# A change to a kernel

A Trainium2 kernel in raw Bass. Each change is traced through the code before it is run; then its result is given, and at the end why.

## The inputs

The reference program's inputs, by name, type and shape:

~~~text
x: float32 [4, 512, 128]
ctx_1024: float32 [4, 32, 128]
mask_BxS2_bk0: bool [4, 32]
mask_BxSxS2_if1: int32 [4, 512, 32]
g_xattn: float32 [4]
g_ffn: float32 [4]
L0_xattn_Wq: float32 [128, 128]
L0_xattn_bq: float32 [128]
L0_xattn_Wk: float32 [128, 128]
L0_xattn_bk: float32 [128]
L0_xattn_Wv: float32 [128, 128]
L0_xattn_bv: float32 [128]
L0_xattn_Wo: float32 [128, 128]
L0_xattn_bo: float32 [128]
L0_ffn_weight: float32 [128, 128]
L0_ffn_bias: float32 [128]
L0_ffn_delta_w: float32 [128, 4]
L0_ffn_delta_act: float32 [1]
L1_xattn_Wq: float32 [128, 128]
L1_xattn_bq: float32 [128]
L1_xattn_Wk: float32 [128, 128]
L1_xattn_bk: float32 [128]
L1_xattn_Wv: float32 [128, 128]
L1_xattn_bv: float32 [128]
L1_xattn_Wo: float32 [128, 128]
L1_xattn_bo: float32 [128]
L1_ffn_Wr: float32 [128, 8]
L1_ffn_br: float32 [8]
L1_ffn_W1: float32 [8, 128, 512]
L1_ffn_b1: float32 [8, 512]
L1_ffn_g1: float32 [8, 512]
L1_ffn_be1: float32 [8, 512]
L1_ffn_W2: float32 [8, 512, 128]
L1_ffn_b2: float32 [8, 128]
L1_ffn_g2: float32 [8, 128]
L1_ffn_be2: float32 [8, 128]
L2_xattn_ln1_g: float32 [128]
L2_xattn_ln1_b: float32 [128]
L2_xattn_ln2_g: float32 [128]
L2_xattn_ln2_b: float32 [128]
L2_xattn_Wq: float32 [128, 1024]
L2_xattn_Wkv: float32 [128, 2048]
L2_xattn_Wo: float32 [1024, 128]
L2_ffn_w_ln1: float32 [128]
L2_ffn_Wq: float32 [128, 1024]
L2_ffn_Wkva: float32 [128, 48]
L2_ffn_Wkvb: float32 [16, 512]
L2_ffn_Wo: float32 [1024, 128]
L2_ffn_w_ln2: float32 [128]
L2_ffn_Wgate: float32 [128, 8]
L2_ffn_expert_bias: float32 [8]
L2_ffn_Wg: float32 [8, 128, 64]
L2_ffn_Wu: float32 [8, 128, 64]
L2_ffn_Wd: float32 [8, 64, 128]
L2_ffn_sWg: float32 [1, 128, 64]
L2_ffn_sWu: float32 [1, 128, 64]
L2_ffn_sWd: float32 [1, 64, 128]
L3_xattn_rms_scale: float32 [128]
L3_xattn_q_w: float32 [4, 128, 32]
L3_xattn_kv_w: float32 [2, 1, 128, 32]
L3_xattn_out_w: float32 [4, 32, 128]
L3_ffn_gate_w: float32 [64, 128]
L3_ffn_gate_bias: float32 [64]
L3_ffn_eg_w: float32 [64, 64, 128]
L3_ffn_eu_w: float32 [64, 64, 128]
L3_ffn_ed_w: float32 [64, 128, 64]
L3_ffn_sg_w: float32 [128, 128]
L3_ffn_su_w: float32 [128, 128]
L3_ffn_sd_w: float32 [128, 128]
~~~

## The kernel

This version passes the check below. Parts that the changes do not touch are left out, as marked.

~~~python
import concourse.bass as bass
from concourse import mybir
from collections import namedtuple
from contextlib import ExitStack
import numpy as np
FP32 = mybir.dt.float32
BF16 = mybir.dt.bfloat16
I32 = mybir.dt.int32
ALU = mybir.AluOpType
ACT = mybir.ActivationFunctionType
AX = mybir.AxisListType
P = 128
B, S, D = 4, 512, 128
T = S // P
K = 32
NK2 = S + K
E8 = 8
F1 = 512
FC = F1 // P
H1, HD1 = 16, 8
H2, HD2 = 16, 64
PAIRS = H2 * HD2 // P
LAT, ROPE, NOPE = 16, 32, 32
# ... lines 24 to 35 left out
def record(**fields):
    return namedtuple("Record", fields)(**fields)
def flamingo_kernel(nc, a, out):
    with ExitStack() as ctx:
        sem_sets = ({}, {})
        def sems(parity, *names):
            for n in names:
                if n not in sem_sets[parity]:
                    sem_sets[parity][n] = ctx.enter_context(nc.semaphore(f"{n}_{'even' if parity == 0 else 'odd'}"))
            return record(**{n: sem_sets[parity][n] for n in names})
# ... lines 46 to 50 left out
        def sb(name, shape, dt=FP32):
            return ctx.enter_context(nc.sbuf_tensor(name, shape, dt))
        psum = ctx.enter_context(nc.psum_tensor("psum", [P, 8 * 512], FP32))
        def bank(i, n=1):
            return psum[:, 512 * i:512 * (i + n)]
        def chained(eng, sem, start=0):
            count = [start]
            def link(instruction):
                count[0] += 1
                instruction.then_inc(sem, 1)
                eng.wait_ge(sem, count[0])
            return link
        loads = []
# ... lines 64 to 72 left out
        def part(region, offset, shape):
            n = int(np.prod(shape[1:]))
            v = region[0:shape[0], offset:offset + n]
            if len(shape) == 3:
                v = v.rearrange("p (a b) -> p a b", a=shape[1])
            if len(shape) == 4:
                v = v.rearrange("p (a b c) -> p a b c", a=shape[1], b=shape[2])
            return v
# ... lines 81 to 86 left out
        region_c = sb("region_c", [P, T * H2 * HD2])
        ident = resident("ident", [P, P], a["c_ident"])
        causal = resident("causal", [P, P], a["c_causal"])
# ... lines 90 to 133 left out
        wq2 = resident("wq2", [P, H2 * HD2], a["L2_xattn_Wq"])
        wkv2 = resident("wkv2", [P, 2 * H2 * HD2], a["L2_xattn_Wkv"])
        wo2 = resident("wo2", [P, PAIRS, D], a["L2_xattn_Wo"].rearrange("(c p) d -> p c d", p=P))
        wl1 = column("wl1", "L2_ffn_w_ln1")
        wl2 = column("wl2", "L2_ffn_w_ln2")
# ... lines 139 to 148 stand in the diff
        wg2 = resident("wg2", [P, E8, 64], a["L2_ffn_Wg"].rearrange("e c i -> c e i"))
        wu2 = resident("wu2", [P, E8, 64], a["L2_ffn_Wu"].rearrange("e c i -> c e i"))
        wd2 = resident("wd2", [P, 4, D], a["L2_ffn_Wd"].rearrange("(c e) i d -> (e i) c d", e=2))
        sgu2 = sb("w_sgu2", [P, 2, 64])
        loads.append((sgu2[:, 0, :], a["L2_ffn_sWg"].rearrange("e c i -> (e c) i")))
        loads.append((sgu2[:, 1, :], a["L2_ffn_sWu"].rearrange("e c i -> (e c) i")))
# ... lines 155 to 168 left out
        pick = sb("pick", [3 * E8, E8, P], BF16)
        wq0s = sb("wq0s", [P, 1])
        bq1s = sb("bq1s", [P, 1])
# ... lines 172 to 185 stand in the diff
        wk3b = sb("wk3b", [P, H3, HD3])
        wv3 = sb("wv3", [P, H3, HD3])
        x = sb("x", [P, T, D])
        mask1 = sb("mask1", [P, T, K], I32)
        mask0 = sb("mask0", [P, K], I32)
# ... lines 191 to 200 stand in the diff
        vo0 = sb("vo0", [K, D])
        kt1 = sb("kt1", [P, K])
# ... lines 203 to 212 left out
        rstd = sb("rstd", [P, T])
# ... lines 214 to 217 left out
        qt = sb("qt", [P, S])
        big = part(region_c, 0, [P, T, 512])
        probs = part(region_c, T * 512, [P, T, 512])
        pt = sb("pt", [P, 2, 512])
        red = sb("red", [P, T * H1])
        red2 = sb("red2", [P, T * H1])
        qtt = part(region_b, 0, [P, PAIRS, S])
# ... lines 225 to 237 stand in the diff
        lg = sb("lg", [P, T, E3])
        lge = sb("lge", [P, T, E3])
# ... lines 240 to 242 left out
        hsb = part(region_b, 0, [P, 2, 512])
        hn = part(region_b, 1024, [P, 2, 512])
        htb = part(region_b, 2048, [P, 2, 512])
# ... lines 246 to 256 stand in the diff
            n = xb.shape[1]
            wide = [P, n, 32]
            w = record(a=work[0], b=work[1])
            link(nc.vector.tensor_reduce(amax, xb, AX.X, ALU.max, apply_absolute_value=True))
# ... lines 261 to 264 left out
            link(nc.vector.reciprocal(amax, scale))
            link(nc.vector.tensor_tensor(w.a, xb, over(amax, 2, wide), ALU.mult))
            link(nc.vector.tensor_scalar(w.a, w.a, -FP4_MAX, FP4_MAX, ALU.max, ALU.min))
            link(nc.vector.tensor_scalar(w.b.bitcast(I32), w.a.bitcast(I32), EXP_BITS, None, ALU.bitwise_and))
            link(nc.vector.tensor_scalar(w.b, w.b, 1.0, ROUND_MAGIC, ALU.max, ALU.mult))
# ... lines 270 to 275 stand in the diff
        big_r2 = big[:, 1, 0:P].rearrange("p (g k) -> p g k", k=32)
        with nc.Block() as block:
            n_loads = len(loads)
            @block.sync
            def _(sp):
                sp.wait_ge(s.zeroed, 1)
                for dst, src in loads:
                    sp.dma_start(dst, src).then_inc(s.loaded, 16)
                sp.wait_ge(s.rows, 1)
                for j in range(3):
                    sp.dma_start(b1_rows[E8 * j:E8 * (j + 1), :], b1_parts[:, j, :]).then_inc(s.rows, 16)
                sp.wait_ge(s.rows, 49)
# ... lines 288 to 291 left out
            def _(act):
# ... lines 293 to 298 left out
                link(nc.scalar.activation(exp2_a[:, :], exp2_a[:, :], ACT.Exp, scale=0.5 * LN2))
# ... lines 300 to 302 left out
                for j in range(LAT):
                    pass
                link(nc.scalar.activation(mqa[:, :, 32:48],
# ... lines 306 to 312 stand in the diff
            @block.tensor
            def _(pe):
# ... lines 315 to 324 stand in the diff
                for e in range(E8):
                    for c in range(FC):
# ... lines 327 to 331 left out
                nc.tensor.transpose(bank(2)[:, 0:P], big[:, 0, 0:P], ident[:, :]).then_inc(s.wq_ready, 1)
            @block.gpsimd
            def _(pool):
                nc.gpsimd.memset(mkvb[:, :, :, :], 0.0).then_inc(s.zeroed, 1)
# ... lines 336 to 350 left out
                link(nc.gpsimd.tensor_tensor(resid, resid, b1_parts[:, 1, :], ALU.subtract))
                nc.gpsimd.tensor_copy(b1_parts[:, 2, :], resid).then_inc(s.rows, 1)
            @block.vector
            def _(dve):
                nc.vector.memset(mqa[:, :, :], 0.0).then_inc(s.dve, 1)
                nc.vector.memset(mqb[:, :, :], 0.0).then_inc(s.dve, 1)
# ... lines 357 to 362 stand in the diff
                dve.wait_ge(s.act, 4)
                link(fp4_quantise(link, fw0[:, :, :], 4, exp2_w[:, :], (big_r, big_r2), red[:, 0:4], red2[:, 0:4]))
# ... lines 365 to 378 left out
                half = HD3 // 2
# ... lines 380 to 397 left out
        NORM = ("stat", "mv", "rstd", "xn", "xt", "xnt")
# ... lines 399 to 404 left out
        def norm_rstd(pool, s, second_eps=None):
# ... lines 406 to 408 left out
            if second_eps is None:
                nc.gpsimd.tensor_tensor(rstd[:, :], rtmp[:, :], neg_half[:, :], ALU.pow).then_inc(s.rstd, 1)
# ... lines 411 to 416 left out
            nc.gpsimd.tensor_tensor(rstd2[:, :], rtmp[:, :], rstd[:, :], ALU.mult).then_inc(s.rstd, 1)
            return 7
        def norm_apply(dve, s, steps, scale, dst, sem):
            dve.wait_ge(s.rstd, steps)
# ... lines 421 to 428 left out
        def softmax_vector(dve, link, s, psum_view, cap, g, j=0, stage=None):
            sc = big[:, j, 0:g * K].rearrange("p (g k) -> p g k", k=K)
            ex = probs[:, j, 0:g * K].rearrange("p (g k) -> p g k", k=K)
            mx, rs = red[:, g * j:g * j + g], red2[:, g * j:g * j + g]
            if stage in (None, 0):
                link(nc.vector.tensor_tensor(sc, psum_view, cap, ALU.min))
                link(nc.vector.tensor_reduce(mx, sc, AX.X, ALU.max))
                nc.vector.tensor_tensor(sc, sc, over(mx, 2, [P, g, K]), ALU.subtract).then_inc(s.shifted, 1)
            if stage in (None, 1):
# ... lines 438 to 440 left out
                nc.vector.tensor_tensor(ex, ex, over(rs, 2, [P, g, K]), ALU.mult).then_inc(s.p, 1)
        def softmax_exp(act, s, g, j=0):
            act.wait_ge(s.shifted, j + 1)
            nc.scalar.activation(probs[:, j, 0:g * K], big[:, j, 0:g * K], ACT.Exp).then_inc(s.exp, 1)
        def top2_vector(dve, link, s, logits, bias):
# ... lines 446 to 455 left out
            link(nc.vector.tensor_reduce(gsum[:, :], c8, AX.X, ALU.add))
            link(nc.vector.reciprocal(gsum[:, :], gsum[:, :]))
            nc.vector.tensor_tensor(c8, c8, over(gsum[:, :], 2, wide), ALU.mult).then_inc(s.comb, 1)
        c0 = sems(1, "loaded", "proj", "kv", "blk", "vo", "cstat", "cn", "ct", "cact", "cdve", "cpool", "cap", "capchain", "kvx")
        a0 = sems(0, *NORM, "q", "qt", "sc", "shifted", "exp", "p", "pt", "pts", "y", "dve")
        f0 = sems(1, *NORM, "quant", "dve", "y")
# ... lines 462 to 469 stand in the diff
        def context_block(b):
            s = c0
            with nc.Block() as block:
# ... lines 473 to 483 left out
                def _(pe):
# ... lines 485 to 490 left out
                    nc.tensor.transpose(bank(3)[:, K:2 * K], ctx_n[:, 1, :], ident[0:K, 0:K]).then_inc(s.ct, 1)
# ... lines 492 to 508 left out
                def _(act):
                    for j, (dst, bias) in enumerate(((kt0, bk0), (vt0, bv0), (kt1, bk1), (vt1, bv1))):
                        act.wait_ge(s.proj, 4)
                        nc.scalar.activation(dst[:, :], bank(0)[:, K * j:K * j + K], ACT.Identity,
                                             bias=bias[:, 0:1]).then_inc(s.kv, 1)
                    act.wait_ge(s.ct, 1)
                    nc.scalar.activation(ctx_nt[:, :], bank(3)[:, 0:K], ACT.Copy).then_inc(s.cact, 1)
# ... lines 516 to 518 left out
                    nc.scalar.activation(vt3[:, :], bank(6)[:, 0:K], ACT.Copy).then_inc(s.cact, 1)
# ... lines 520 to 522 left out
                    nc.scalar.activation(vo3[:, :], bank(4)[:, 0:P], ACT.Copy).then_inc(s.cact, 1)
                @block.gpsimd
                def _(pool):
# ... lines 526 to 533 left out
                    for dst, src in ((kblk1, kt1), (vblk1, vt1)):
                        nc.gpsimd.tensor_tensor(dst[:, :, :], over(src[:, :], 1, [P, H1, K]),
                                                over(hmask1[:, :], 2, [P, H1, K]), ALU.mult).then_inc(s.blk, 1)
# ... lines 537 to 567 left out
        def small_attention(s, layer, rstd_eps, heads, scale):
# ... lines 569 to 571 left out
            with nc.Block() as block:
# ... lines 573 to 612 left out
                def _(pe):
# ... lines 614 to 622 left out
                    keys = kt0[:, :] if layer == 0 else kblk3[:, :, :].rearrange("p h k -> p (h k)")
                    for t in range(T):
                        mm = nc.tensor.matmul(bank(3)[:, width * t:width * (t + 1)], qt[:, P * t:P * (t + 1)],
                                              keys, start=True, stop=True)
# ... lines 627 to 675 left out
        def attention_1():
            s = a1
            with nc.Block() as block:
# ... lines 679 to 719 left out
                def _(pe):
# ... lines 721 to 732 left out
                    for t in range(T):
# ... lines 734 to 739 left out
                        mm.then_inc(s.pt, 1)
# ... lines 741 to 747 left out
        def moe_1():
            s = f1
            n_items = E8 * T
            with nc.Block() as block:
# ... lines 752 to 756 left out
                def _(pool):
# ... lines 758 to 768 left out
                    def rows(e):
# ... lines 770 to 776 left out
                        nc.gpsimd.tensor_tensor(acc[:, :, :], acc[:, :, :], y, ALU.add).then_inc(s.acc, 1)
                        pool.wait_ge(s.acc, e + 1)
                    for i in range(n_items):
                        hidden(i)
                        if i % T == T - 1 and i >= T:
                            rows(i // T - 1)
                    rows(E8 - 1)
                @block.scalar
                def _(act):
                    act.wait_ge(s.xt, 1)
                    nc.scalar.activation(xnt[:, :], bank(0), ACT.Copy).then_inc(s.xnt, 1)
# ... lines 788 to 794 stand in the diff
                            act.wait_ge(s.hn, i - 1)
                        nc.scalar.activation(hsb[:, i % 2, :], bank(1 + i % 2), ACT.Relu).then_inc(s.relu, 1)
                    def copy_hidden(i):
# ... lines 798 to 800 left out
                        nc.scalar.activation(htb[:, i % 2, :], bank(3 + i % 2), ACT.Copy).then_inc(s.hts, 1)
# ... lines 802 to 814 left out
                def _(dve):
# ... lines 816 to 821 left out
                    nc.vector.tensor_copy(acc[:, :, :], bank(6).rearrange("p (t d) -> p t d", t=T)).then_inc(s.be, 1)
# ... lines 823 to 833 left out
                    def rows_bias(e):
                        dve.wait_ge(s.y, T * (e + 1))
                        if e >= 2:
                            dve.wait_ge(s.acc, e - 1)
                        nc.vector.tensor_tensor(ysb[:, e % 2, :, :], bank(5 + e % 2).rearrange("p (t d) -> p t d", t=T),
                                                over(bias2[:, D * e:D * e + D], 1, [P, T, D]), ALU.add).then_inc(s.yb, 1)
# ... lines 840 to 865 left out
                    dve.wait_ge(s.acc, E8)
# ... lines 867 to 869 left out
                def _(pe):
# ... lines 871 to 876 left out
                    def gate_rows():
# ... lines 878 to 881 left out
                        pe.wait_ge(s.gts, 1)
# ... lines 883 to 894 left out
                    def turn(i):
                        pe.wait_ge(s.hn, i + 1)
                        if i >= 2:
                            pe.wait_ge(s.hts, i - 1)
                        for c in range(FC):
                            mm = nc.tensor.transpose(bank(3 + i % 2)[:, P * c:P * (c + 1)],
                                                     hn[:, i % 2, P * c:P * (c + 1)], ident[:, :])
                        mm.then_inc(s.ht, 1)
# ... lines 903 to 915 left out
                    for i in range(n_items + 3):
                        if i < n_items:
                            hidden(i)
                        if 2 <= i <= n_items + 1:
                            turn(i - 2)
# ... lines 921 to 948 stand in the diff
                        mm = nc.tensor.matmul(s_bank(i)[:, n - P:n], ident_h[:, :], causal_h[:, :],
                                              start=False, stop=True, skip_group_check=True)
                    if n > 512:
# ... lines 952 to 1080 stand in the diff
            @block.vector
            def _(dve):
                nc.vector.tensor_copy(ident_h[:, :], ident[:, :])
                nc.vector.tensor_copy(causal_h[:, :], causal[:, :])
# ... lines 1085 to 1096 stand in the diff
                jobs.append(("q", c, 0, S))
                jobs.append(("k", c, 0, S))
            jobs_kc = PAIRS
            with nc.Block() as block:
                @block.sync
                def _(sp):
# ... lines 1103 to 1109 stand in the diff
                    pe.wait_ge(s.xnt, 1)
                    for c in range(PAIRS):
                        mm = nc.tensor.matmul(bank(6)[:, K * c:K * (c + 1)], wkv2[:, P * c:P * (c + 1)], kvt[:, S:NK2],
                                              start=True, stop=True)
                    mm.then_inc(s.pq, 1)
                    for n, (kind, c, lo, hi) in enumerate(jobs):
                        w = wq2 if kind == "q" else wkv2
                        if n >= 4:
                            pe.wait_ge(s.ev_act, n // 2 - 1) if n % 2 == 0 else pe.wait_ge(s.ev_dve, n // 2)
                        nc.tensor.matmul(bank(n % 4), w[:, P * c:P * (c + 1)], kvt[:, 0:S], start=True,
                                         stop=True).then_inc(s.pq, 1)
                    for n in range(10):
                        k, half = n // 2, n % 2
                        rows = P if k < 4 else K
                        if n >= 2:
                            pe.wait_ge(s.vq, n - 1)
                        nc.tensor.matmul(bank(4 + n % 2)[0:rows, :], kvt[:, P * k:P * k + rows],
                                         wkv2[:, H2 * HD2 + 512 * half:H2 * HD2 + 512 * (half + 1)],
                                         start=True, stop=True).then_inc(s.pq, 1)
                    pe.wait_ge(s.ev_act, PAIRS)
                    pe.wait_ge(s.ev_dve, PAIRS + 1)
                    pe.wait_ge(s.vq, 10)
                    heads.tensor(pe)
                @block.scalar
                def _(act):
# ... lines 1135 to 1137 left out
                    for c in range(PAIRS):
                        act.wait_ge(s.pq, 2 + 2 * c)
                        nc.scalar.activation(qtt[:, c, :], bank((2 * c) % 4), ACT.Copy,
                                             scale=float(HD2) ** -0.5).then_inc(s.ev_act, 1)
                    for n in range(10):
# ... lines 1143 to 1148 stand in the diff
                @block.vector
                def _(dve):
                    norm_stats(dve, s, x)
                    norm_apply(dve, s, 7, rstd2, xn, s.xn)
                    dve.wait_ge(s.pq, 1)
                    nc.vector.tensor_copy(ktt[:, :, S:NK2], bank(6)[:, 0:K * PAIRS].rearrange("p (c k) -> p c k", k=K)).then_inc(s.ev_dve, 1)
                    for c in range(PAIRS):
# ... lines 1156 to 1173 stand in the diff
                def _(sp):
                    clear_set(sp, 0)
                @block.gpsimd
                def _(pool):
                    norm_rstd(pool, s, LN_EPS)
                    for n in range(PAIRS + 1):
                        pool.wait_ge(s.sinm, n + 1)
# ... lines 1181 to 1186 stand in the diff
                    pe.wait_ge(s.xnt, 1)
                    for n in range(PAIRS + 1):
                        if n >= 2:
                            pe.wait_ge(s.cosm, n - 1)
                            pe.wait_ge(s.sinm, n - 1)
# ... lines 1192 to 1196 left out
                        mm.then_inc(s.pq, 1)
# ... lines 1198 to 1200 left out
                    mm.then_inc(s.lat, 1)
                    pe.wait_ge(s.rot, PAIRS + 1)
                    heads.tensor(pe)
                @block.scalar
                def _(act):
# ... lines 1206 to 1212 stand in the diff
                def _(dve):
                    norm_stats(dve, s, x)
                    norm_apply(dve, s, 7, rstd2, xn, s.xn)
                    for n in range(PAIRS + 1):
                        dve.wait_ge(s.pq, n + 1)
                        dst = ktt[:, 0, 0:S] if n == 0 else qtt[:, n - 1, :]
                        if n >= 2:
                            dve.wait_ge(s.rot, n - 1)
                        nc.vector.tensor_tensor(dst, bank(2 * (n % 2)), cos2[:, :], ALU.mult).then_inc(s.cosm, 1)
                        nc.vector.tensor_tensor(pt[:, n % 2, :], bank(2 * (n % 2) + 1), sin2[:, :], ALU.mult).then_inc(s.sinm, 1)
                    heads.vector(dve)
# ... lines 1224 to 1230 stand in the diff
                    dve.wait_ge(s.y1, T + 1)
                    nc.vector.scalar_tensor_tensor(out=x[:, :, :], in0=y1[:, :, :], scalar=gate[:, 1, 2:3],
                                                   in1=x[:, :, :], op0=ALU.mult, op1=ALU.add)
        def swiglu_items(s, items, layer):
            n_items = len(items)
            def tensor(pe):
# ... lines 1237 to 1247 left out
                def turn(i):
                    it = items[i]
                    pe.wait_ge(s.hc, i + 1)
                    if i >= 2:
                        pe.wait_ge(s.hts, i - 1)
                    for c in range((it.w + P - 1) // P):
                        w = min(P, it.w - P * c)
                        mm = nc.tensor.transpose(bank(4 + i % 2)[0:w, P * c:P * (c + 1)],
                                                 hn[:, i % 2, P * c:P * c + w], ident[:, :])
                    mm.then_inc(s.ht, 1)
# ... lines 1258 to 1273 left out
            def scalar(act):
# ... lines 1275 to 1280 left out
                def copy(i):
                    it = items[i]
                    rows = min(P, it.w)
# ... lines 1284 to 1287 left out
                    nc.scalar.activation(htb[0:rows, i % 2, 0:cols], bank(4 + i % 2)[0:rows, 0:cols],
                                         ACT.Copy).then_inc(s.hts, 1)
# ... lines 1290 to 1307 left out
            def gpsimd(pool):
                for i, it in enumerate(items):
                    pool.wait_ge(s.hu, i + 1)
                    if it.shared:
                        pool.sem_inc(s.hc, 1) if False else nc.gpsimd.tensor_copy(red[:, 0:1], neg_half[:, 0:1]).then_inc(s.hc, 1)
                        continue
                    if i >= 2:
                        pool.wait_ge(s.ht, i - 1)
                    else:
                        pool.wait_ge(s.comb, 1)
                    n_e = 512 // 64
                    nc.gpsimd.tensor_tensor(hn[:, i % 2, :].rearrange("p (e k) -> p e k", k=64),
                                            ysb[:, i % 2, :, :].rearrange("p t (e k) -> p (t e) k", k=64),
                                            over(it.gate, 2, [P, n_e, 64]), ALU.mult).then_inc(s.hc, 1)
            return record(tensor=tensor, vector=vector, scalar=scalar, gpsimd=gpsimd)
        def moe_2():
# ... lines 1324 to 1331 left out
            work = swiglu_items(s, items, 2)
# ... lines 1333 to 1376 left out
        def moe_3(b):
            s = e3
            items = []
            for t in range(T):
                items.append(record(t=t, shared=True, w=SH3, up=(sgu3[:, :, :].rearrange("p a k -> p (a k)"),),
                                             down=[sd3[:, :]], first=True, last=False, gate=None))
                for c in range(CH3):
                    items.append(record(t=t, shared=False, w=512, gate=comb[:, t, 8 * c:8 * c + 8],
                                                 up=(eg3[:, c, :], eu3[:, c, :]),
                                                 down=[ed3[:, 4 * c + j, :] for j in range(4)], first=False,
                                                 last=(c == CH3 - 1)))
            work = swiglu_items(s, items, 3)
# ... lines 1389 to 1465 left out
def kernel(**inputs):
# ... lines 1467 to 1478 left out
    rows = np.arange(P)
# ... lines 1480 to 1510 left out
    wo = i["L2_ffn_Wo"].reshape(4, 4, HD2, D)[:, :, :NOPE]
# ... lines 1512 to 1531 left out
~~~

## The check

Each version is built for the chip and then run in the instruction-level simulator with its race detector on. The run must end, and the outputs must be finite and agree with the reference within bounds. A version can fail by a data race, a semaphore race, a deadlock, NaN or inf, wrong values, a read of memory that it has not written, or a refusal by the build. The simulator fills memory that was never written with NaN and refuses most reads of bytes that still belong to an earlier tile. The race detector takes semaphore waits and drains, with what follows from them, as order. Queue order serves between TensorE's matmuls and transposes, except in the row-tile case below; on another engine it does not order a compute instruction's write after an earlier compute instruction's read, whatever the distance. It also counts as data races, when nothing orders them, two engines on one PSUM bank and 32-partition quadrant, reads included; two matmuls from different row tiles of one tiling mode into one bank and quadrant; and two Pool instructions in which different Q7 cores both read or both write the same 16 partitions, the cores being counted from each operand's start partition. A wait on an engine's compute instruction covers its earlier compute instructions. Most reads of SBUF or PSUM bytes last written under another tensor's name are refused, padding included.

## Change 1, to the kernel above

~~~diff
--- before.py
+++ after.py
@@ -139,10 +139,10 @@
         mq2 = early(region_b, 2560, "mq2", [P, H2, HD2], a["L2_ffn_Wq"].rearrange("d (h k) -> d h k", k=HD2))
         mqt2 = early(region_b, 3584, "mqt2", [P, 4, D], a["L2_ffn_WqT_nope"])
         mkva = resident("mkva", [P, LAT + ROPE], a["L2_ffn_Wkva"])
-        mkvb = sb("w_mkvb", [P, 4, 4, LAT])
+        mkvb = sb("w_mkvb", [P, 4, 4, 2 * LAT])
         for g in range(4):
             for j in range(4):
-                loads.append((mkvb[32 * j:32 * j + 32, g, j, :], a["L2_ffn_WkvbT"][4 * g + j]))
+                loads.append((mkvb[32 * j:32 * j + 32, g, j, 0:LAT], a["L2_ffn_WkvbT"][4 * g + j]))
         mwo = early(region_c, 3584, "mwo", [P, 4, D], a["L2_ffn_Wo_nope"])
         wgate2 = resident("wgate2", [P, E8], a["L2_ffn_Wgate"])
         bgate2 = row_on_all("bgate2", "L2_ffn_expert_bias", E8)
@@ -172,14 +172,13 @@
         exp2_w = sb("exp2_w", [P, 4])
         exp2_a = sb("exp2_a", [P, 1])
         wqt0 = sb("wqt0", [P, D])
-        b1_parts = sb("b1_parts", [E8, 3, F1], BF16)
         b1_rows = sb("b1_rows", [3 * E8, F1], BF16)
         bias2 = sb("bias2", [P, E8 * D])
         mqa = sb("mqa", [P, H2, 64])
         mqb = sb("mqb", [P, H2, 64])
         mka = sb("mka", [P, 2, 64])
         mkb = sb("mkb", [P, 2, 64])
-        mvo = sb("mvo", [P, 2, D])
+        mvo = sb("mvo", [P, 4, D])
         scale3 = sb("scale3", [P, 1])
         wq3b = sb("wq3b", [P, H3, HD3])
         wk3a = sb("wk3a", [P, H3, HD3])
@@ -191,10 +190,12 @@
         cap0 = sb("cap0", [P, K])
         cap1 = sb("cap1", [P, T, K])
         cap3 = sb("cap3", [P, K])
-        captmp = sb("captmp", [P, T, K])
+        work = sb("work", [P, T * D])
+        acc = part(work, 0, [P, T, D])
+        captmp = part(work, 0, [P, T, K])
         ctx_tok = sb("ctx_tok", [K, D])
         ctx_t = sb("ctx_t", [P, K])
-        ctx_n = sb("ctx_n", [K, 2, D])
+        ctx_n = part(work, T * K, [K, 2, D])
         ctx_nt = sb("ctx_nt", [P, K])
         kt0 = sb("kt0", [P, K])
         vt0 = sb("vt0", [P, K])
@@ -225,13 +226,14 @@
         ktt = part(region_a, 5 * H2 * HD2, [P, PAIRS, NK2])
         kvt = sb("kvt", [P, NK2])
         vtok = part(region_a, 0, [P, 5, H2 * HD2])
-        ao = part(region_c, 0, [P, T, H2 * HD2])
-        psb = sb("psb", [P, 2, NK2])
+        aot = part(region_c, 0, [P, PAIRS, S])
+        psb = sb("psb", [P, 3, NK2])
         ptb = sb("ptb", [P, 2, 5, P])
         nmax = sb("nmax", [P, T * H2])
         psum_of = sb("psum_of", [P, T * H2])
         rinv = sb("rinv", [P, T * H2])
-        latv = sb("latv", [P, T, LAT])
+        latv = sb("latv", [P, T, 2 * LAT])
+        qpad = sb("qpad", [P, 2, S])
         y1 = sb("y1", [P, T, D])
         m8 = sb("m8", [P, T, 8])
         m8b = sb("m8b", [P, T, 8])
@@ -246,11 +248,10 @@
         hstat = sb("hstat", [P, 2, 6])
         hmv = sb("hmv", [P, 2, 2])
         hr = sb("hr", [P, 2, 2])
-        acc = sb("acc", [P, T, D])
         ysb = sb("ysb", [P, 2, T, D])
         vblk1 = ysb[:, 0, :, :].rearrange("p t (h k) -> p (t h) k", k=K)
         yr = part(region_b, 3072, [P, 2, T, D])
-        gate_t = sb("gate_t", [E8, S])
+        gate_t = pt[0:E8, 0, :]
         def over(ap, axis, shape):
             return ap.unsqueeze(axis).broadcast_to(shape)
         def fp4_quantise(link, xb, groups, exp2_d, work, amax, scale):
@@ -270,6 +271,7 @@
             link(nc.vector.tensor_tensor(w.a, w.a, w.b, ALU.add))
             link(nc.vector.tensor_tensor(w.a, w.a, w.b, ALU.subtract))
             return nc.vector.tensor_tensor(w.a, w.a, over(scale, 2, wide), ALU.mult)
+        b1_parts = part(region_c, 2048, [E8, 3, F1 // 2]).bitcast(BF16)
         w2_gained = nc.dram_tensor("w2_gained", (P, E8 * FC, D), FP32, kind="Internal").ap()
         s = sems(0, "zeroed", "loaded", "act", "dve", "pool", "pe", "rows", "wq_ready", "w2_scaled")
         big_r = big[:, 0, 0:P].rearrange("p (g k) -> p g k", k=32)
@@ -306,7 +308,7 @@
                                           bank(0)[:, 0:256].rearrange("p (h l) -> p h l", l=LAT),
                                           ACT.Copy, scale=rtmp[:, 0:1]))
                 act.wait_ge(s.pe, 2)
-                link(nc.scalar.activation(mvo[:, :, :], bank(1)[:, 0:256].rearrange("p (c d) -> p c d", c=2),
+                link(nc.scalar.activation(mvo[:, :, :], bank(1).rearrange("p (c d) -> p c d", c=4),
                                           ACT.Copy))
                 act.wait_ge(s.wq_ready, 2)
                 link(nc.scalar.activation(wqt0[:, :], bank(2)[:, 0:P], ACT.Copy))
@@ -315,10 +317,10 @@
                 pe.wait_ge(s.loaded, 16 * n_loads)
                 for g in range(4):
                     mm = nc.tensor.matmul(bank(0)[:, 64 * g:64 * g + 64], mqt2[:, g, :],
-                                          mkvb[:, g, :, :].rearrange("p j l -> p (j l)"), start=True, stop=True)
+                                          mkvb[:, g, :, 0:LAT], start=True, stop=True)
                 mm.then_inc(s.pe, 1)
                 for g in range(4):
-                    mm = nc.tensor.matmul(bank(1)[64 * (g % 2):64 * (g % 2) + 64, 128 * (g // 2):128 * (g // 2) + 128],
+                    mm = nc.tensor.matmul(bank(1)[:, 128 * g:128 * g + 128],
                                           mkvb[:, g, :, :].rearrange("p j l -> p (j l)"), mwo[:, g, :],
                                           start=True, stop=True)
                 mm.then_inc(s.pe, 1)
@@ -357,6 +359,8 @@
                 link = chained(dve, s.dve, 2)
                 nc.vector.memset(mka[:, :, :], 0.0)
                 nc.vector.memset(latv[:, :, :], 0.0)
+                nc.vector.memset(qpad[:, :, :], 0.0)
+                nc.vector.memset(ptb[:, :, 4, :], 0.0)
                 link(nc.vector.memset(mkb[:, :, :], 0.0))
                 dve.wait_ge(s.loaded, 16 * n_loads)
                 dve.wait_ge(s.pool, 1)
@@ -462,8 +466,8 @@
         a1 = sems(0, *NORM, "q", "qt", "sc", "shifted", "exp", "p", "pt", "pts", "y", "dve")
         f1 = sems(1, *NORM, "logits", "gshift", "gexp", "comb", "gt", "gts", "h", "relu", "hstat", "hmv", "hrstd",
                   "hn", "ht", "hts", "y", "yb", "yrelu", "ystat", "ymv", "yrstd", "yn", "yg", "acc", "be", "dve", "pool")
-        a2 = sems(0, *NORM, "pq", "ev_act", "ev_dve", "vq", "s", "mx", "ex", "tp", "pev", "cev", "o", "ri", "on", "ot", "ots", "y")
-        f2 = sems(1, *NORM, "pq", "cosm", "sinm", "rot", "lat", "latv", "vq", "s", "mx", "ex", "tp", "pev", "cev", "o", "ri", "on", "ot", "ots", "y", "y1")
+        a2 = sems(0, *NORM, "pq", "ev_act", "ev_dve", "vq", "s", "mx", "ex", "tp", "pev", "cev", "o", "ri", "on", "qp", "pn", "zero", "y")
+        f2 = sems(1, *NORM, "pq", "cosm", "sinm", "rot", "lat", "latv", "vq", "s", "mx", "ex", "tp", "pev", "cev", "o", "ri", "on", "qp", "pn", "y", "y1")
         e2 = sems(0, *NORM, "logits", "gshift", "gexp", "comb", "g", "silu", "hu", "hc", "ht", "hts", "y", "dve", "x")
         a3 = sems(1, *NORM, "q", "cosm", "sinm", "qt", "sc", "shifted", "exp", "p", "pt", "pts", "y", "dve")
         e3 = sems(0, *NORM, "logits", "sig", "comb", "g", "silu", "hu", "hc", "ht", "hts", "y", "dve", "x", "stored")
@@ -788,7 +792,7 @@
                     act.wait_ge(s.gshift, 1)
                     nc.scalar.activation(lge[:, :, 0:8], lge[:, :, 0:8], ACT.Exp).then_inc(s.gexp, 1)
                     act.wait_ge(s.gt, 1)
-                    nc.scalar.activation(gate_t[:, :], bank(7)[0:E8, :], ACT.Copy).then_inc(s.gts, 1)
+                    nc.scalar.activation(gate_t, bank(7)[0:E8, :], ACT.Copy).then_inc(s.gts, 1)
                     def relu_hidden(i):
                         act.wait_ge(s.h, i + 1)
                         if i >= 2:
@@ -921,28 +925,35 @@
                         if i >= 3:
                             down(i - 3)
         def attend(s, spec):
-            per = spec.heads_per_bank
-            n_items = T * H2
-            groups = n_items // per
-            first_v = spec.first_v
+            n_items = H2 * T
+            per = P // spec.vw
+            groups = H2 // per
             def s_bank(i):
                 return psum[:, 1024 * (i % 2):1024 * (i % 2) + 1024]
             def t_bank(i):
                 return bank(4 + i % 2)
-            def o_bank(g):
-                return bank(6 + g % 2)
-            def last(g):
-                return per * (g + 1) - 1
+            o_bank, c_bank = bank(6), bank(7)
+            def keys(i):
+                return spec.keys(i % T)
+            def group_end(i):
+                return (i + 1) % (per * T) == 0
+            def gpsimd(pool):
+                for h in range(H2):
+                    spec.queries_ready(pool, h)
+                    if h >= 1:
+                        pool.wait_ge(s.qp, h)
+                    if h >= 2:
+                        pool.wait_ge(s.s, T * (h - 1))
+                    lo = 64 * (h % 2)
+                    nc.gpsimd.tensor_copy(qpad[lo:lo + 64, h % 2, :], qtt[lo:lo + 64, h // 2, :]).then_inc(s.qp, 1)
             def tensor(pe):
                 def scores(i):
-                    t, h = i // H2, i % H2
+                    h, t, n = i // T, i % T, keys(i)
                     if i >= 2:
                         pe.wait_ge(s.ex, i - 1)
-                    lo = 64 * (h % 2)
-                    q = qtt[lo:lo + spec.rows, h // 2, P * t:P * (t + 1)]
-                    n = spec.keys(t)
-                    if i >= 2 and n > 512:
-                        pe.wait_ge(s.cev, i - 1)
+                    if t == 0:
+                        pe.wait_ge(s.qp, h + 1)
+                    q = qpad[:, h % 2, P * t:P * (t + 1)]
                     mm = nc.tensor.matmul(s_bank(i)[:, 0:min(n, 512)], q, spec.kt(h, 0, min(n, 512)),
                                           start=True, stop=True)
                     if spec.causal:
@@ -952,129 +963,94 @@
                         mm = nc.tensor.matmul(s_bank(i)[:, 512:n], q, spec.kt(h, 512, n), start=True, stop=True)
                     mm.then_inc(s.s, 1)
                 def turn(i):
-                    t = i // H2
-                    pe.wait_ge(s.ex, i + 1)
+                    pe.wait_ge(s.pn, i + 1)
                     if i >= 2:
                         pe.wait_ge(s.pev, i - 1)
-                    for k in range(min(spec.keys(t), 512) // P):
-                        mm = nc.tensor.transpose(t_bank(i)[:, P * k:P * (k + 1)], psb[:, i % 2, P * k:P * (k + 1)],
+                    for k in range(min(keys(i), 512) // P):
+                        mm = nc.tensor.transpose(t_bank(i)[:, P * k:P * (k + 1)], psb[:, i % 3, P * k:P * (k + 1)],
                                                  ident[:, :])
-                    if spec.keys(t) > 512:
-                        if i >= 2:
-                            pe.wait_ge(s.cev, i - 1)
-                        mm = nc.tensor.transpose(s_bank(i)[0:K, 640:640 + P], psb[:, i % 2, 512:512 + K], ident[:, :])
+                    if keys(i) > 512:
+                        if i >= 1:
+                            pe.wait_ge(s.cev, i)
+                        mm = nc.tensor.transpose(c_bank[0:K, 0:P], psb[:, i % 3, 512:512 + K], ident[:, :])
                     mm.then_inc(s.tp, 1)
                 def values(i):
-                    t, h, g = i // H2, i % H2, i // per
+                    h, t = i // T, i % T
                     pe.wait_ge(s.pev, i + 1)
-                    if spec.keys(t) > 512:
+                    if keys(i) > 512:
                         pe.wait_ge(s.cev, i + 1)
-                    if i % per == 0 and g >= 2:
-                        pe.wait_ge(s.on, g - 1)
+                    if i % (per * T) == 0 and i > 0:
+                        pe.wait_ge(s.on, i // (per * T))
                     if i == 0:
-                        first_v(pe)
-                    full = min(spec.keys(t), 512) // P
-                    o = o_bank(g)[:, spec.vw * (i % per):spec.vw * (i % per + 1)]
-                    for k in range(full):
-                        mm = nc.tensor.matmul(o, ptb[:, i % 2, k, :], spec.v(h, k), start=(k == 0),
-                                              stop=(k == full - 1 and spec.keys(t) <= 512))
-                    if spec.keys(t) > 512:
-                        mm = nc.tensor.matmul(o, ptb[0:K, i % 2, 4, :], vtok[0:K, 4, HD2 * h:HD2 * (h + 1)],
-                                              start=False, stop=True)
+                        spec.values_ready(pe)
+                    lo = spec.vw * (h % per)
+                    n_k = (keys(i) + P - 1) // P
+                    for k in range(n_k):
+                        mm = nc.tensor.matmul(o_bank[lo:lo + spec.vw, P * t:P * (t + 1)], spec.v(h, k),
+                                              ptb[:, i % 2, k, :], start=(k == 0), stop=(k == n_k - 1))
                     mm.then_inc(s.o, 1)
-                for i in range(n_items + 2):
+                for i in range(n_items + 3):
                     if i < n_items:
                         scores(i)
-                    if 1 <= i <= n_items:
-                        turn(i - 1)
-                    if i >= 2:
-                        values(i - 2)
-                chunks = H2 * spec.vw // P
+                    if 2 <= i < n_items + 2:
+                        turn(i - 2)
+                    if i >= 3:
+                        values(i - 3)
+                pe.wait_ge(s.on, groups)
                 for t in range(T):
-                    for half in range(0, chunks, 4):
-                        j = t * ((chunks + 3) // 4) + half // 4
-                        w = min(4, chunks)
-                        pe.wait_ge(s.on, (t + 1) * groups // T)
-                        if j >= 2:
-                            pe.wait_ge(s.ots, j - 1)
-                        for c in range(w):
-                            mm = nc.tensor.transpose(t_bank(j)[:, P * c:P * (c + 1)],
-                                                     ao[:, t, P * (half + c):P * (half + c + 1)], ident[:, :])
-                        mm.then_inc(s.ot, 1)
-                        pe.wait_ge(s.ots, j + 1)
-                        for c in range(w):
-                            mm = nc.tensor.matmul(bank(0)[:, P * t:P * (t + 1)], pt[:, j % 2, P * c:P * (c + 1)],
-                                                  spec.wo[:, half + c, :], start=(half + c == 0),
-                                                  stop=(half + c == chunks - 1))
-                        if half + w == chunks:
-                            mm.then_inc(s.y, 1)
-                        else:
-                            mm.then_inc(s.y, 0) if False else None
+                    for g in range(groups):
+                        mm = nc.tensor.matmul(bank(0)[:, P * t:P * (t + 1)], aot[:, g, P * t:P * (t + 1)],
+                                              spec.wo[:, g, :], start=(g == 0), stop=(g == groups - 1))
+                mm.then_inc(s.y, 1)
             def vector(dve):
                 def row_max(i):
-                    n = spec.keys(i // H2)
                     dve.wait_ge(s.s, i + 1)
-                    nc.vector.tensor_reduce(nmax[:, i:i + 1], s_bank(i)[:, 0:n], AX.X, ALU.max,
+                    nc.vector.tensor_reduce(nmax[:, i:i + 1], s_bank(i)[:, 0:keys(i)], AX.X, ALU.max,
                                             negate=True).then_inc(s.mx, 1)
+                def normalise(i):
+                    dve.wait_ge(s.ex, i + 1)
+                    nc.vector.reciprocal(rinv[:, i:i + 1], psum_of[:, i:i + 1]).then_inc(s.ri, 1)
+                    dve.wait_ge(s.ri, i + 1)
+                    row = psb[:, i % 3, 0:keys(i)]
+                    nc.vector.tensor_scalar(row, row, rinv[:, i:i + 1], None, ALU.mult).then_inc(s.pn, 1)
                 def copy_context(i):
-                    if spec.keys(i // H2) > 512:
-                        dve.wait_ge(s.tp, i + 1)
-                        if i >= 2:
-                            dve.wait_ge(s.o, i - 1)
-                        nc.vector.tensor_copy(ptb[0:K, i % 2, 4, :], s_bank(i)[0:K, 640:640 + P]).then_inc(s.cev, 1)
-                def copy_tiles(i):
-                    n = min(spec.keys(i // H2), 512)
                     dve.wait_ge(s.tp, i + 1)
                     if i >= 2:
                         dve.wait_ge(s.o, i - 1)
-                    nc.vector.tensor_copy(ptb[:, i % 2, 0:n // P, :], t_bank(i)[:, 0:n].rearrange("p (k q) -> p k q", q=P)).then_inc(s.pev, 1)
-                def normalise(g):
-                    lo = per * g
-                    dve.wait_ge(s.o, last(g) + 1)
-                    nc.vector.reciprocal(rinv[:, lo:lo + per], psum_of[:, lo:lo + per]).then_inc(s.ri, 1)
-                    dve.wait_ge(s.ri, g + 1)
-                    t, part = lo // H2, (lo % H2) * spec.vw
-                    dst = ao[:, t, part:part + per * spec.vw].rearrange("p (h k) -> p h k", k=spec.vw)
-                    nc.vector.tensor_tensor(dst, o_bank(g)[:, 0:per * spec.vw].rearrange("p (h k) -> p h k", k=spec.vw),
-                                            over(rinv[:, lo:lo + per], 2, [P, per, spec.vw]), ALU.mult).then_inc(s.on, 1)
-                for i in range(n_items + 4):
+                    nc.vector.tensor_copy(ptb[0:K, i % 2, 4, :], c_bank[0:K, 0:P]).then_inc(s.cev, 1)
+                for i in range(n_items + 2):
                     if i < n_items:
                         row_max(i)
-                    if spec.dve_copies(i - 1) and 1 <= i <= n_items:
-                        copy_tiles(i - 1)
                     if 1 <= i <= n_items:
-                        copy_context(i - 1)
-                    if i >= 3 and (i - 3) % per == per - 1 and (i - 3) < n_items:
-                        normalise((i - 3) // per)
+                        normalise(i - 1)
+                    if i >= 2 and keys(i - 2) > 512:
+                        copy_context(i - 2)
             def scalar(act):
                 def exps(i):
-                    n = spec.keys(i // H2)
+                    n = keys(i)
                     act.wait_ge(s.mx, i + 1)
-                    if i >= 2:
-                        act.wait_ge(s.tp, i - 1)
-                    nc.scalar.activation(psb[:, i % 2, 0:n], s_bank(i)[:, 0:n], ACT.Exp, bias=nmax[:, i:i + 1],
+                    if i >= 3:
+                        act.wait_ge(s.tp, i - 2)
+                    nc.scalar.activation(psb[:, i % 3, 0:n], s_bank(i)[:, 0:n], ACT.Exp, bias=nmax[:, i:i + 1],
                                          accum_out=psum_of[:, i:i + 1]).then_inc(s.ex, 1)
                 def copy_tiles(i):
-                    n = min(spec.keys(i // H2), 512)
+                    n = min(keys(i), 512)
                     act.wait_ge(s.tp, i + 1)
                     if i >= 2:
                         act.wait_ge(s.o, i - 1)
-                    act.wait_ge(s.pev, i)
                     nc.scalar.activation(ptb[:, i % 2, 0:n // P, :], t_bank(i)[:, 0:n].rearrange("p (k q) -> p k q", q=P),
                                          ACT.Copy).then_inc(s.pev, 1)
-                for i in range(n_items + 1):
+                def copy_heads(i):
+                    act.wait_ge(s.o, i + 1)
+                    nc.scalar.activation(aot[:, i // (per * T), :], o_bank, ACT.Copy).then_inc(s.on, 1)
+                for i in range(n_items + 3):
                     if i < n_items:
                         exps(i)
-                    if i >= 1 and not spec.dve_copies(i - 1):
-                        copy_tiles(i - 1)
-                chunks = H2 * spec.vw // P
-                for j in range(T * ((chunks + 3) // 4)):
-                    w = min(4, chunks) * P
-                    act.wait_ge(s.ot, j + 1)
-                    if j >= 2:
-                        act.wait_ge(s.ot, j + 1)
-                    nc.scalar.activation(pt[:, j % 2, 0:w], t_bank(j)[:, 0:w], ACT.Copy).then_inc(s.ots, 1)
-            return record(tensor=tensor, vector=vector, scalar=scalar)
+                    if 2 <= i < n_items + 2:
+                        copy_tiles(i - 2)
+                    if i >= 3 and group_end(i - 3):
+                        copy_heads(i - 3)
+            return record(tensor=tensor, vector=vector, scalar=scalar, gpsimd=gpsimd)
         ident_h = sb("ident_h", [P, P], BF16)
         causal_h = sb("causal_h", [P, P], BF16)
         with nc.Block() as block:
@@ -1085,12 +1061,12 @@
         def attention_2():
             s = a2
             spec = record(
-                heads_per_bank=8, rows=HD2, vw=HD2, causal=False, wo=wo2,
+                vw=HD2, causal=False, wo=wo2,
                 keys=lambda t: NK2,
-                kt=lambda h, lo, hi: ktt[64 * (h % 2):64 * (h % 2) + 64, h // 2, lo:hi],
+                kt=lambda h, lo, hi: ktt[:, h // 2, lo:hi],
                 v=lambda h, k: vtok[:, k, HD2 * h:HD2 * (h + 1)],
-                dve_copies=lambda i: False,
-                first_v=lambda pe: pe.wait_ge(s.vq, 10))
+                queries_ready=lambda pool, h: pool.wait_ge(s.ev_act, h // 2 + 1),
+                values_ready=lambda pe: pe.wait_ge(s.vq, 10))
             heads = attend(s, spec)
             jobs = []
             for c in range(PAIRS):
@@ -1103,7 +1079,11 @@
                     clear_set(sp, 1)
                 @block.gpsimd
                 def _(pool):
+                    nc.gpsimd.memset(vtok[:, 4, :], 0.0).then_inc(s.zero, 1)
                     norm_rstd(pool, s, LN_EPS)
+                    pool.wait_ge(s.rstd, 7)
+                    pool.wait_ge(s.zero, 1)
+                    heads.gpsimd(pool)
                 @block.tensor
                 def _(pe):
                     transpose_tokens(pe, s, xn, bank(7))
@@ -1143,6 +1123,8 @@
                         k, half = n // 2, n % 2
                         rows = P if k < 4 else K
                         act.wait_ge(s.pq, 2 + 2 * PAIRS + n)
+                        if n == 8:
+                            act.wait_ge(s.zero, 1)
                         nc.scalar.activation(vtok[0:rows, k, 512 * half:512 * (half + 1)], bank(4 + n % 2)[0:rows, :],
                                              ACT.Copy).then_inc(s.vq, 1)
                     heads.scalar(act)
@@ -1156,18 +1138,18 @@
                         dve.wait_ge(s.pq, 3 + 2 * c)
                         nc.vector.tensor_copy(ktt[:, c, 0:S], bank((2 * c + 1) % 4)).then_inc(s.ev_dve, 1)
                     heads.vector(dve)
-                    dve.wait_ge(s.y, T)
+                    dve.wait_ge(s.y, 1)
                     nc.vector.scalar_tensor_tensor(out=x[:, :, :], in0=bank(0).rearrange("p (t d) -> p t d", t=T),
                                                    scalar=gate[:, 0, 2:3], in1=x[:, :, :], op0=ALU.mult, op1=ALU.add)
         def attention_2f():
             s = f2
             spec = record(
-                heads_per_bank=16, rows=LAT + ROPE, vw=LAT, causal=True, wo=mvo,
+                vw=2 * LAT, causal=True, wo=mvo,
                 keys=lambda t: P * (t + 1),
-                kt=lambda h, lo, hi: ktt[64 * (h % 2):64 * (h % 2) + LAT + ROPE, 0, lo:hi],
+                kt=lambda h, lo, hi: ktt[:, 0, lo:hi],
                 v=lambda h, k: latv[:, k, :],
-                dve_copies=lambda i: False,
-                first_v=lambda pe: pe.wait_ge(s.latv, 1))
+                queries_ready=lambda pool, h: pool.wait_ge(s.rot, h // 2 + 2),
+                values_ready=lambda pe: pe.wait_ge(s.latv, 1))
             heads = attend(s, spec)
             with nc.Block() as block:
                 @block.sync
@@ -1181,6 +1163,8 @@
                         pool.wait_ge(s.cosm, n + 1)
                         dst = ktt[:, 0, 0:S] if n == 0 else qtt[:, n - 1, :]
                         nc.gpsimd.tensor_tensor(dst, dst, pt[:, n % 2, :], ALU.add).then_inc(s.rot, 1)
+                    pool.wait_ge(s.rot, PAIRS + 1)
+                    heads.gpsimd(pool)
                 @block.tensor
                 def _(pe):
                     transpose_tokens(pe, s, xn, bank(7))
@@ -1206,7 +1190,7 @@
                     act.wait_ge(s.xt, 1)
                     nc.scalar.activation(xnt[:, :], bank(7), ACT.Copy).then_inc(s.xnt, 1)
                     act.wait_ge(s.lat, 1)
-                    nc.scalar.activation(latv[:, :, :], bank(6)[:, 0:LAT * T].rearrange("p (t l) -> p t l", l=LAT),
+                    nc.scalar.activation(latv[:, :, 0:LAT], bank(6)[:, 0:LAT * T].rearrange("p (t l) -> p t l", l=LAT),
                                          ACT.Copy).then_inc(s.latv, 1)
                     heads.scalar(act)
                 @block.vector
@@ -1224,7 +1208,7 @@
                     for t in range(T):
                         nc.vector.tensor_scalar(xn[:, t, :], x[:, t, :], mv[:, t, 0:1], rstd[:, t:t + 1],
                                                 ALU.subtract, ALU.mult).then_inc(s.y1, 1)
-                    dve.wait_ge(s.y, T)
+                    dve.wait_ge(s.y, 1)
                     dve.wait_ge(s.y1, T)
                     nc.vector.tensor_tensor(y1[:, :, :], xn[:, :, :], bank(0).rearrange("p (t d) -> p t d", t=T),
                                             ALU.add).then_inc(s.y1, 1)
~~~

### Trace

1. The hunks in order.
- mkvb last dim goes from 16 to 32; loads go to `0:LAT`.
- b1_parts leaves its own tensor; mvo becomes [P,4,D].
- work [P,512] now holds acc, captmp and ctx_n.
- aot (region_c) replaces ao; psb gets 3 slots; latv gets 32 columns; qpad is new.
- gate_t becomes a view of pt; b1_parts becomes a view of region_c at 2048.
- Setup: mvo evacuation, bank(0)/bank(1) matmuls, memsets of qpad and ptb chunk 4.
- Semaphores qp, pn, zero in; ot, ots out.
- attend is rewritten, with a Pool part.
- attention_2 and attention_2f get new specs, a vtok memset, a latv slice and `y` waits of 1.

2. Setup of mkvb and mvo. Pool's `memset(mkvb[:, :, :, :], 0.0)` covers all 32 columns, sp waits `s.zeroed` before the loads, and PE waits `s.loaded`. The padding columns are therefore zero. `mkvb[:, g, :, 0:LAT]` streams 4x16 = 64 elements into 64 columns of bank 0. The rhs has three dims and the output two; the element counts match, and nothing printed shows a rule against it. In bank 1, lhsT is 4*32 = 128 columns and the output is 128 columns at 128g; g=3 ends at 512, one bank. Row 32j+l of group g is head 4g+j, latent l. The ACT copy reads all 512 columns as c=4 into mvo, matching [P,4,128].

3. Does b1_parts in region_c collide during setup? region_c has 4*16*64 = 4096 floats. b1_parts takes 3*256 = 768 floats, 2048 to 2815; bitcast gives [8,3,512] BF16 as before. The quantiser's workspace lies in `big`, below 2048; mwo takes 3584 to 4095. Other early loads are left out. Pool writes b1_parts, and sp waits `s.rows` 1 before reading and 49 afterwards. No printed overlap.

4. work: captmp takes floats 0 to 127 and ctx_n 128 to 383, disjoint. acc covers all 512, but moe_1 and context_block are separate `nc.Block`s, and the tensor name is one. `work` inside fp4_quantise is a parameter and in moe_2/moe_3 a local, so no name clash. gate_t in pt: attention_1 uses pt in its own block, and the printed lines of moe_1 use pt only through gate_t.

5. Space. Removed: 3072+512+1024+2048 = 6656 bytes. Added: mkvb 1024, mvo 1024, psb 2176, latv 256, qpad 4096 = 8576. Growth is 1920 bytes; the total cannot be formed. Semaphores grow by one at most.

6. qpad. Slot 0 receives only partitions 0 to 63 (even h), slot 1 only 64 to 127, so the other half keeps the setup zero. The DVE memsets precede `link(memset(mkb))`, whose wait covers them. Then q times the full 128-row ktt gives just the right head. For attention_2f, rows 48 to 63 of each half come from zeroed mqa columns; rotation writes all 128 partitions of ktt and qtt, so nothing unwritten is multiplied.
Reuse: copying h=2 waits `s.s >= T*1 = 4`, the end of head 0's items 0..3; h=15 waits 56, items up to 55, head 13. PE at t==0 waits `qp >= h+1`. Correct.

7. Pool cores. A copy starting at partition 64 uses cores counted from 64, whereas the rotations start at 0. Is that ordered? attention_2f has `pool.wait_ge(s.rot, PAIRS + 1)` first; attention_2 waits rstd 7 and zero 1; each later copy waits `qp >= h`. The Trainium skill's GPSIMD page says consecutive Pool instructions are no barrier and a semaphore wait is needed; these waits are that. queries_ready: ev_act `h//2+1` runs 1..8 with 8 ACT increments; rot `h//2+2` runs 2..9 with 9 increments.

8. Scores banks. Item i uses banks 0-1 or 2-3; i=2 waits ex 1, so exp(0) has read them, and exp waits mx, so the maximum has too. The projection users of banks 0..5 are cleared by ev_act, ev_dve and vq in attention_2, and by `rot` 9 in attention_2f, whose additions wait cosm and sinm.

9. psb has 3 slots. exps(3) rewrites slot 0 after `tp >= 1`, turn(0), which itself waited `pn >= 1`. normalise(i) waits ex i+1, waits its own ri between reciprocal and multiply, and then increments pn. No unordered access.

10. Transposes. turn(i) uses bank 4+i%2 after pev i-1, which is copy_tiles(i-2). c_bank 7 has one slot: turn(1) waits cev 1, that is copy_context(0). Bank 7's earlier use, the token transpose, ends at xnt. ptb slot reuse: both copies wait `o >= i-1`, values(i-2). `act.wait_ge(s.pev, i)` goes because only ACT increments pev now, and the Trainium skill describes that queue as strict FIFO.

11. Fifth chunk in attention_2: n_k = (544+127)//128 = 5, and 128 rows are contracted. Who wrote ptb rows 32..127 of chunk 4? The setup memset; copy_context writes only 0:K. vtok rows 32..127 of chunk 4: Pool's memset with `zero`; ACT at n==8 waits zero before writing rows 0..31, and n==9 follows it. PE waits vq 10. Both operands are written and the padding contributes zero. In attention_2f, n_k is 1..4 and latv columns 16..31 stay zero, because ACT writes only `0:LAT`.

12. Output bank 6. attention_2 has per=2, lo 0 or 64; attention_2f has per=4, lo 0, 32, 64, 96, legal column tile starts in the TensorEngine page. All use 128 rows, so no different row tiles. The PSUM page states that start clears bits of bank x quadrant, not data; each t group closes before the next start, so finished columns survive. After 8 (or 16) items copy_heads waits `o >= i+1` and copies 128x512; the next group's first value waits `on`. The earlier contents of bank 6 are released by ev_dve 9, or by latv 1 through values_ready at i==0.

13. Final product. groups is 8 or 4, and aot[:, g] rows 64*(h%2)+d or 32*(h%4)+l match wo2's (c p) rows and mvo's rows. PE waits `on >= groups`; ACT's last exp is earlier in its queue and bank 0 is free. y is incremented once after the t loop and both consumers wait 1; no wait on ot/ots remains in the printed lines.

14. Deadlock by trip, i=10. PE: scores(10) needs ex 9; turn(8) needs pn 9, made in DVE trip 9 from ex 9, and cev 8, from DVE trip 9, needing tp 8 of PE trip 9. values(7) needs pev 8 (ACT trip 9, tp 8) and cev 8. ACT trip 9 needs mx 10 (scores(9)) and tp 7. At i=11, values(8) in attention_2 needs on 1: copy_heads(7) in ACT trip 10 needs o 8, PE trip 10. Everything points backwards. Last trips: PE turn(63) at 65, values(63) at 66; DVE normalise(63) at 64, copy_context(63) at 65; ACT copy_tiles(63) at 65, copy_heads(63) at 66. All ranges meet.

15. Weighing. No fault follows from printed lines. Remaining exposure is space, the three-dim moving operand and unseen users of region_c. The riskiest new access is the full-height fifth-chunk product, closed by `act.wait_ge(s.zero, 1)` with the ptb setup memset. The forecast is a pass.

Verdict before the run: it passes the check (chance of passing: 80 in 100).

### Result

The version passed the check.

## Why change 1 passed

A near version failed with a data race:

~~~text
RaceCondition: Serialization hazard (Pool instruction with Q7 core 4 reading SBUF partitions 64-79 then Pool instruction with Q7 core 0 reading SBUF partitions 64-79): the earlier instruction is Pool instruction #181 and engine Pool is only synchronized with Pool instructions through #179 when the current instruction issues; two Q7 cores both reading, or both writing, the same 16 SBUF partitions at the same time can corrupt data and hang the Pool engine (seen on trn2 hardware). Make the Pool engine wait for the earlier instruction's completion before it issues the current one.
Earlier instruction:
[cut]
~~~

From that version to this one:

~~~diff
--- before.py
+++ after.py
@@ -941,4 +941,6 @@
                 for h in range(H2):
                     spec.queries_ready(pool, h)
+                    if h >= 1:
+                        pool.wait_ge(s.qp, h)
                     if h >= 2:
                         pool.wait_ge(s.s, T * (h - 1))
@@ -1080,4 +1082,6 @@
                     nc.gpsimd.memset(vtok[:, 4, :], 0.0).then_inc(s.zero, 1)
                     norm_rstd(pool, s, LN_EPS)
+                    pool.wait_ge(s.rstd, 7)
+                    pool.wait_ge(s.zero, 1)
                     heads.gpsimd(pool)
                 @block.tensor
@@ -1160,4 +1164,5 @@
                         dst = ktt[:, 0, 0:S] if n == 0 else qtt[:, n - 1, :]
                         nc.gpsimd.tensor_tensor(dst, dst, pt[:, n % 2, :], ALU.add).then_inc(s.rot, 1)
+                    pool.wait_ge(s.rot, PAIRS + 1)
                     heads.gpsimd(pool)
                 @block.tensor
~~~

The change is most fragile where Pool's new copies follow full-height Pool work. With `lo = 64`, `qpad[lo:lo + 64, ...]` starts at partition 64, so Q7 core 0 serves partitions 64-79. A rotation add on `dst`, starting at 0, has core 4 read them. The deciding rule, from the message, is that two cores must not both read the same 16 partitions without a wait. The Trainium skill's GPSIMD page agrees that consecutive Pool instructions are no barrier between cores.

The message as printed names no source lines; the likely pair is the last rotation in `attention_2f` and the copy for h=1. `queries_ready` there asks only for `rot` 2. DVE's own `rot` wait at n=8 asks for 7, so Pool, after `sinm` 9, knows rotations 0 to 6 are complete; 7 and 8 stay open. That fits "#181" against "through #179", with #181 the rotation n=8. In `attention_2` the `ev_act` chain already runs back to `rstd` 7.

In the passing version `pool.wait_ge(s.rot, PAIRS + 1)` waits for all 9 rotations. `pool.wait_ge(s.qp, h)` at h=1 also waits for the h=0 copy, which covers Pool's earlier instructions. Either alone should close this pair; not run. The kernel before the change had no such Pool copies in `attend`.

On a chip. No chip run of this version is shown, and a pass in the simulator leaves that open.

The trace in hindsight. The forecast was right. Step 7 decided it: it raised the core mapping for starts at 64 and closed it with `pool.wait_ge(s.rot, PAIRS + 1)` and `qp >= h`. Step 15 ranked the fifth-chunk product as the riskiest access, but the near run broke at the Pool copies of step 7. The pass settles, for build and simulator, the doubts about space, the three-dim moving operand in `mkvb[:, g, :, 0:LAT]` and unseen users of region_c. Step 3 on the other early loads and step 6 on the zeroed query rows rested partly on left-out lines. The trace named no fault.

To carry over. When a Pool instruction starting at partition 64 follows Pool work starting at 0, list which Q7 core touches each 16 partitions and find a wait covering the last earlier instruction; a data wait such as `rot` 2 may stop short of it.
